# A change to a kernel

A Trainium2 kernel in raw Bass. Each change is traced through the code before it is run; then its result is given, and at the end why.

## The inputs

From the reference program:

~~~python
kernel_name = 'mk_prb_d2_jaxref_r8_184e05'
~~~

The reference program's inputs, by name, type and shape:

~~~text
L0_attn_h_t: float32 [8, 1024, 128]
L0_attn_W_DQ: float32 [128, 32]
L0_attn_b_DQ: float32 [32]
L0_attn_W_UQ: float32 [32, 1024]
L0_attn_b_UQ: float32 [1024]
L0_attn_W_DKV: float32 [128, 32]
L0_attn_b_DKV: float32 [32]
L0_attn_W_UK: float32 [32, 1024]
L0_attn_b_UK: float32 [1024]
L0_attn_W_UV: float32 [32, 1024]
L0_attn_b_UV: float32 [1024]
L0_attn_W_QR: float32 [32, 256]
L0_attn_b_QR: float32 [256]
L0_attn_W_KR: float32 [128, 32]
L0_attn_b_KR: float32 [32]
L0_attn_W_O: float32 [1024, 128]
L0_attn_b_O: float32 [128]
L0_ffn_router_w: float32 [8, 128]
L0_ffn_w_gate: float32 [8, 256, 128]
L0_ffn_w_up: float32 [8, 256, 128]
L0_ffn_w_down: float32 [8, 128, 256]
L1_attn_qkv_w: float32 [384, 128]
L1_attn_qkv_b: float32 [384]
L1_attn_proj_w: float32 [128, 128]
L1_attn_proj_b: float32 [128]
L1_ffn_router_weight: float32 [8, 128]
L1_ffn_router_bias: float32 [8]
L1_ffn_gate_up_proj: float32 [8, 512, 128]
L1_ffn_gate_up_proj_bias: float32 [8, 512]
L1_ffn_down_proj: float32 [8, 128, 256]
L1_ffn_down_proj_bias: float32 [8, 128]
~~~

## The kernel

This version passes the check below. Parts that the changes do not touch are left out, as marked.

~~~python
from contextlib import ExitStack
import numpy as np
import concourse.bass as bass
from concourse import mybir
F32 = mybir.dt.float32
F32R = mybir.dt.float32r
ALU = mybir.AluOpType
ACT = mybir.ActivationFunctionType
X = mybir.AxisListType.X
P = 128
BATCH = 8
SEQ = 1024
NT = SEQ // P
D = 128
BANK = 512
HALVES = SEQ // BANK
LN_EPS = 1e-5
H0, DK, DC, DR = 8, 128, 32, 32
KD = DC + DR
SCALE = 1.0 / float(np.sqrt(DK + DR))
QUAD = P // DC
QUADS = H0 // QUAD
GROUPS = QUADS * NT
TILES = GROUPS * QUAD
# ... lines 25 to 34 left out
GATES_STEP = QUAD + NT * QUAD + 3
UNIT_STEP = STEPS + T_LAG
NORM_STATS = 8
NORM_VAR = 13
# ... lines 39 to 42 left out
E, F = 8, 256
FH = F // P
UNITS = E * FH * HALVES
# ... lines 46 to 49 left out
EARLY_UNITS = 4
# ... lines 51 to 57 stand in the diff
FLOW_VALUES = 15
FLOW_KV = 19
# ... lines 60 to 69 stand in the diff
    quad, s = divmod(w, QUAD + NT * QUAD)
    if not 0 <= w < STEPS:
        return None, None
    return (quad * QUAD + s, None) if s < QUAD else (None, quad * NT * QUAD + s - QUAD)
# ... lines 74 to 79 stand in the diff
    def at(self, b, k):
        return k if b is None else b.times(self.per) + (self.start + k)
# ... lines 82 to 88 left out
def two_layer_kernel(nc, ins, out):
    with ExitStack() as ctx:
        def sb(name, shape, dt=F32):
            return ctx.enter_context(nc.sbuf_tensor(name, shape, dt))
        def signal(name, per=0, start=0):
            return Signal(ctx.enter_context(nc.semaphore(name)), per, start)
        x_in = sb("x_in", [P, NT, D])
        x_mid = sb("x_mid", [P, NT, D])
# ... lines 97 to 105 left out
        probs = sb("probs", [P, 3, SEQ])
# ... lines 107 to 117 left out
        weighted = room[:, 3 * SEQ:5 * SEQ].rearrange("p (n c) -> p n c", n=NT)
        tmp = room[:, 5 * SEQ:6 * SEQ].rearrange("p (n c) -> p n c", n=NT)
        v_comp = room[:, 6 * SEQ:7 * SEQ].rearrange("p (n c) -> p n c", n=NT)
        q_normT = room[:, 7 * SEQ:8 * SEQ]
        heads_out, heads_outT = tmp, room[:, 6 * SEQ:7 * SEQ]
        flow_q, flow_k, flow_v = qkv[:, :, 0:D], qkv[:, :, D:2 * D], qkv[:, :, 2 * D:3 * D]
        def heads(x):
            return x.rearrange("p n (h d) -> p n h d", d=D1)
        def per_head(x):
            return x.rearrange("p (n h) -> p n h", n=NT).unsqueeze(3).to_broadcast([P, NT, H1, D1])
        sums_eps = latent[:, :, :].rearrange("p n c -> p (n c)")
        inv_flow = sb("inv_flow", [P, 2, NT * H1])
        conserved = weighted[:, 0:2, D:2 * D]
        sink_alloc = weighted[:, 2, D:2 * D]
        source_exp = weighted[:, 3, D:2 * D]
# ... lines 133 to 135 left out
        gate_w = sb("gate_w", [P, NT, E])
        r_a, r_b, r_c, r_d, r_e = (sb(f"r_{c}", [P, NT, E]) for c in "abcde")
# ... lines 138 to 155 stand in the diff
        ones = ones_column[:, :].to_broadcast([P, P])
# ... lines 157 to 163 left out
        b_dkv = sb("b_dkv", [P, DC])
        w_o = sb("w_o", [P, QUADS, D])
        b_o = sb("b_o", [P, D])
        w_gate_up = [sb(f"w_gate_up{l}", [P, E * FH, 2, P]) for l in range(2)]
        w_down = [sb(f"w_down{l}", [P, E * FH, D]) for l in range(2)]
        w_router = [sb(f"w_router{l}", [P, E]) for l in range(2)]
# ... lines 170 to 180 stand in the diff
            v = room[0:parts, take[0]:take[0] + n]
# ... lines 182 to 192 left out
        b_o_in = prep(P, D)
        ps = ctx.enter_context(nc.psum_tensor("ps", [P, 8, BANK], F32))
        def banks(a, n=2):
            return ps[:, a:a + n, :].rearrange("p a b -> p (a b)")
        weights_in = signal("weights_in")
        pool_consts = signal("pool_consts")
# ... lines 199 to 201 left out
        x_loaded = signal("x_loaded", 16, start=16)
# ... lines 203 to 210 stand in the diff
        normT_ready = signal("normT_ready", 4, start=2)
# ... lines 212 to 225 left out
        low_copied = signal("low_copied", TILES)
        high_copied = signal("high_copied", TILES)
# ... lines 228 to 232 left out
        o_added = signal("o_added", GROUPS)
        x_high_ready = signal("x_high_ready", 2)
        x_low_ready = signal("x_low_ready", 2)
        w_high_ready = signal("w_high_ready", 2 * E * FH)
        w_low_ready = signal("w_low_ready", 2 * E * FH)
        logits_mm = signal("logits_mm", 2)
# ... lines 239 to 259 stand in the diff
        qk_ready = signal("qk_ready", 1)
        sums_mm = signal("sums_mm", 2)
        sums2_taken = signal("sums2_taken", 1)
# ... lines 263 to 269 stand in the diff
        flow_act = signal("flow_act", 2)
        v_ready = signal("v_ready", 1)
# ... lines 272 to 277 left out
        proj_mm = signal("proj_mm", 2)
        proj_added = signal("proj_added", 2)
        loads = [
            (uq_T, "UQ_T"), (uk_T, "UK_T"), (uv_T, "UV_T"), (wo_heads, "W_O"), (b_uv, "b_UV"), (dq_T, "DQ_T"),
            (b_dq1, "b_DQ1"), (q_rope, "Q_rope"), (w_k[:, :], "W_K"), (b_k[:, :], "b_K"), (w_dkv[:, :], "W_DKV"),
# ... lines 283 to 291 stand in the diff
        @block.sync
        def _(sp):
            for dst, name in loads:
                sp.dma_start(dst, ins[name]).then_inc(weights_in.sem, 16)
            for dst, name, n in rows:
                sp.dma_start(dst[:, 0:n], ins[name].partition_broadcast(P)).then_inc(weights_in.sem, 16)
            sp.dma_start(x_in[:, :, :], ins["x"][0, :, :].rearrange("(n p) d -> p n d", p=P)
                         ).then_inc(x_loaded.sem, 16)
            sp.sem_inc(y_stored.sem, 1)
            with sp.Fori(0, BATCH) as index:
                b = Sequence(sp, index)
# ... lines 303 to 330 stand in the diff
            nc.gpsimd.affine_select(out=earlier[:, :, :], in_=earlier[:, :, :], compare_op=ALU.is_ge, fill=0.0,
                                    base=-1, pattern=[[1, E], [-1, E]], channel_multiplier=0
                                    ).then_inc(pool_consts.sem, 1)
            def inverse_deviation(b, k):
                pool.wait_ge(var_ready.sem, var_ready.at(b, k))
                nc.gpsimd.tensor_tensor(rstd[:, :], var_eps[:, :], minus_half[:, :], ALU.pow
                                        ).then_inc(rstd_ready.sem, 1)
# ... lines 338 to 392 stand in the diff
            for l in range(2):
                nc.scalar.mul(w_down[l][:, :, :], w_down[l][:, :, :], 0.5).then_inc(prep_act.sem, 1)
            def copy_xT(b, l, before, bank):
                for c in range(2):
                    act.wait_ge(normT_ready.sem, normT_ready.at(b, before + c + 1))
                    nc.scalar.copy(xT[l][:, c * BANK:(c + 1) * BANK], ps[:, bank + c, :]).then_inc(xT_ready.sem, 1)
            def router_exp(b, k):
# ... lines 400 to 412 stand in the diff
                                     bias=b_k[KD:P, :])
                nc.scalar.activation(keys[0:KD, :], banks(6)[0:KD, :], ACT.Identity, bias=b_k[0:KD, :]
# ... lines 415 to 417 left out
            with act.Fori(0, BATCH) as index:
# ... lines 419 to 423 left out
                def split_high(l):
# ... lines 425 to 428 left out
# ... lines 429 to 435 stand in the diff
                    t = use_of(w - T_LAG)[1]
                    if t is not None:
                        act.wait_ge(pT_low.sem, pT_low.at(b, t + 1))
                        if t >= 2 * QUAD:
                            act.wait_ge(u_ready.sem, u_ready.at(b, t // QUAD - 1))
                        nc.scalar.copy(probsT[:, t % (2 * QUAD), 0:BANK], ps[:, 4, :]).then_inc(low_copied.sem, 1)
# ... lines 442 to 444 left out
                    if t is not None:
# ... lines 446 to 451 left out
                        nc.scalar.activation(probs[:, t % 3, :], banks(2 * (t % 2)), ACT.Exp,
                                             bias=neg_max[:, t % 4:t % 4 + 1],
                                             accum_out=row_sum[:, g % 2, t % QUAD:t % QUAD + 1]
# ... lines 455 to 462 stand in the diff
                        if g >= 2:
                            act.wait_ge(u_scaled.sem, u_scaled.at(b, g - 1))
                        nc.scalar.copy(scale_sb[:, g % 2, :], ps[:, 6 + g % 2, P:2 * P]).then_inc(scale_ready.sem, 1)
                for w in range(UNIT_STEP):
                    attention_step(w)
                    if w == STEPS - 1:
                        split_high(0)
                        split_weights_high(0, 0)
# ... lines 471 to 511 stand in the diff
                    if u >= 2:
                        act.wait_ge(g_free.sem, g_free.at(b, UNITS + u - 1))
                    nc.scalar.activation(ffn_t[:, u % 2, :], ffn_g[u % 4], ACT.Tanh, scale=0.5 * ALPHA
# ... lines 515 to 519 left out
                    if u == FLOW_ALLOC:
                        act.wait_ge(conserved_ready.sem, conserved_ready.at(b, 1))
                        nc.scalar.activation(sink_alloc, conserved[:, 0, :], ACT.Tanh, scale=0.5
                                             ).then_inc(flow_act.sem, 1)
                        nc.scalar.activation(source_exp, conserved[:, 1, :], ACT.Exp).then_inc(flow_act.sem, 1)
                    if u == FLOW_HEADS - 1:
                        for c in range(2):
                            act.wait_ge(headsT_mm.sem, headsT_mm.at(b, c + 1))
                            nc.scalar.copy(heads_outT[:, c * BANK:(c + 1) * BANK], ps[:, 6 + c, :]
# ... lines 529 to 535 stand in the diff
# ... lines 536 to 585 left out
            with dve.Fori(0, BATCH) as index:
# ... lines 587 to 650 left out
                def route_four():
# ... lines 652 to 665 left out
                    link(nc.vector.tensor_reduce(r_s1[:, :], r_e[:, :, :], X, ALU.add))
                    link(nc.vector.reciprocal(r_s1[:, :], r_s1[:, :]))
# ... lines 668 to 679 stand in the diff
                    nc.vector.tensor_tensor(x_low, xT[l][:, :], x_high.bitcast(F32), ALU.subtract
                                            ).then_inc(x_low_ready.sem, 1)
                def split_weights_low(l, f):
                    dve.wait_ge(w_high_ready.sem, w_high_ready.at(b, l * E * FH + f + 1))
                    nc.vector.tensor_tensor(w_split[:, f % 4, 1, :],
                                            w_gate_up[l][:, f, :, :].rearrange("p a b -> p (a b)"),
                                            w_split[:, f % 4, 0, :].bitcast(F32), ALU.subtract
                                            ).then_inc(w_low_ready.sem, 1)
# ... lines 688 to 731 left out
                for w in range(UNIT_STEP):
# ... lines 733 to 751 left out
# ... lines 752 to 767 stand in the diff
                        if k == 0:
                            dve.wait_ge(x_loaded.sem, x_loaded.at(b, 16))
                        last = norm_stats(x_in, (2 * k, 2 * k + 1))
# ... lines 771 to 774 left out
                    if NORM_APPLY <= u < NORM_APPLY + NT // 2:
# ... lines 776 to 778 left out
# ... lines 779 to 788 stand in the diff
                dve.wait_ge(rstd_ready.sem, rstd_ready.at(b, 2))
                norm_apply(1, x_mid, range(NT))
# ... lines 791 to 805 left out
                def flow_step(u):
# ... lines 807 to 856 left out
                    if u == FLOW_OUT - 1:
                        for c in range(2):
                            dve.wait_ge(heads_mm.sem, heads_mm.at(b, c + 1))
                            half = slice(4 * c, 4 * c + 4)
                            nc.vector.tensor_tensor(heads(heads_out[:, half, :]),
                                                    ps[:, 6 + c, :].rearrange("p (n h d) -> p n h d", n=4, d=D1),
# ... lines 863 to 869 stand in the diff
                                x_mid[:, 4 * c:4 * c + 4, :], x_mid[:, 4 * c:4 * c + 4, :],
# ... lines 871 to 879 stand in the diff
                    dve.wait_ge(up_copied.sem, up_copied.at(b, u + 1))
                    nc.vector.tensor_scalar(ffn_u[u % 4], ffn_u[u % 4], 1.0 + LIMIT, 1.0 - LIMIT,
                                            ALU.min, ALU.max)
                    dve.wait_ge(tanh_done.sem, tanh_done.at(b, UNITS + u + 1))
                    nc.vector.scalar_tensor_tensor(ffn_g[u % 4], ffn_t[:, u % 2, :], 1.0, ffn_g[u % 4],
# ... lines 885 to 903 stand in the diff
            mm.then_inc(prep_mm.sem, 1)
# ... lines 905 to 927 left out
            def key_projection(b, before):
                pe.wait_ge(xT_ready.sem, xT_ready.at(b, before + 2))
                for c in range(HALVES):
                    mm = nc.tensor.matmul(ps[:, 6 + c, :], w_k[:, :], xT[0][:, c * BANK:(c + 1) * BANK],
                                          start=True, stop=True)
                mm.then_inc(k_proj.sem, 1)
            def router(b, l, bank, column):
                for n in range(NT):
# ... lines 936 to 953 stand in the diff
                    if u == 0:
                        pe.wait_ge(x_low_ready.sem, x_low_ready.at(b, l + 1))
                    if c == 0:
                        pe.wait_ge(w_low_ready.sem, w_low_ready.at(b, l * E * FH + f + 1))
                    half = slice(c * BANK, (c + 1) * BANK)
                    for k, bank in enumerate((u % 2, 2 + u % 2)):
                        for part, (h, tokens) in enumerate(((0, x_high), (0, x_low), (1, x_high))):
# ... lines 961 to 976 stand in the diff
                if l == 1:
                    for n in range(NT):
                        if n >= 2:
                            pe.wait_ge(z_ready.sem, z_ready.at(b, n - 1))
                        nc.tensor.matmul(ps[:, 6 + n % 2, 0:3 * D], xT[1][:, n * P:(n + 1) * P], w_qkv[:, :],
# ... lines 982 to 1004 stand in the diff
                b = Sequence(pe, index)
                def scores(t):
# ... lines 1007 to 1016 left out
                    mm.then_inc(scores_ready.sem, 1)
                def transpose_probs(t):
                    pe.wait_ge(exp_done.sem, exp_done.at(b, t + 1))
                    for c, (copied, done) in enumerate(((low_copied, pT_low), (high_copied, pT_high))):
                        if t >= 1:
# ... lines 1022 to 1029 stand in the diff
                                                     probs[:, t % 3, k * P:(k + 1) * P], ident[:, :])
                        mm.then_inc(done.sem, 1)
                def values(g, i):
                    if i == 0:
                        pe.wait_ge(low_copied.sem, low_copied.at(b, (g + 1) * QUAD))
# ... lines 1035 to 1058 left out
                def attention_step(w):
# ... lines 1060 to 1071 left out
                    if w == 0:
# ... lines 1073 to 1075 left out
                        mm.then_inc(latent_mm.sem, 1)
                        router(b, 0, 5, NT * DC)
                    if t is not None:
                        scores(t)
# ... lines 1080 to 1089 stand in the diff
                    for i in range(4):
# ... lines 1091 to 1100 left out
                def flow_step(u):
# ... lines 1102 to 1138 left out
                    if u == FLOW_HEADS:
                        for n in range(NT):
                            if n % 4 == 0:
                                pe.wait_ge(heads_ready.sem, heads_ready.at(b, n // 4 + 1))
                            mm = nc.tensor.transpose(ps[:, 6 + n // 4, (n % 4) * P:(n % 4 + 1) * P],
                                                     heads_out[:, n, :], ident[:, :])
                            if n % 4 == 3:
                                mm.then_inc(headsT_mm.sem, 1)
# ... lines 1147 to 1154 stand in the diff
                        pe.wait_ge(qnT_ready.sem, qnT_ready.at(b, 2))
# ... lines 1156 to 1158 left out
                pe.wait_ge(proj_added.sem, proj_added.at(b, 2))
                key_projection(b, 2)
def kernel(**inputs):
    import concourse.bacc as _bacc
    from concourse.bass_utils import run_bass_kernel_spmd as _run
    def get(name):
        return np.asarray(inputs[name])
# ... lines 1166 to 1169 left out
    a0, a1, f0, f1 = "L0_attn_", "L1_attn_", "L0_ffn_", "L1_ffn_"
# ... lines 1171 to 1176 left out
    def down(w):
        return w.transpose(2, 0, 1).reshape(FH, P, E, D).transpose(1, 2, 0, 3).reshape(P, E * FH, D)
    def column(bias):
        return bias.reshape(E * FH, P).T
    arrays = {
# ... lines 1182 to 1199 left out
        "down1": down(get(f1 + "down_proj")),
# ... lines 1201 to 1211 stand in the diff
    arrays = {f"in_{k}": np.ascontiguousarray(v) for k, v in arrays.items()}
# ... lines 1213 to 1219 left out
~~~

## The check

Each version is built for the chip and then run in the instruction-level simulator with its race detector on. The run must end, and the outputs must be finite and agree with the reference within bounds. A version can fail by a data race, a semaphore race, a deadlock, NaN or inf, wrong values, a read of memory that it has not written, or a refusal by the build. The simulator fills memory that was never written with NaN and refuses most reads of bytes that still belong to an earlier tile.

## Change 1, to the kernel above

~~~diff
--- before.py
+++ after.py
@@ -51,7 +51,6 @@
 FLOW_SIGMOID = 0
 FLOW_SUMS = 4
 FLOW_WEIGHTS = (3, 4, 5, 6, 7, 8)
-FLOW_BIAS = 22
 FLOW_SUMS2 = 11
 FLOW_CONSERVED = (10, 11, 12, 13)
 FLOW_ALLOC = 14
@@ -60,10 +59,11 @@
 FLOW_OUT = 22
 FLOW_HEADS = 25
 FLOW_PROJ = 28
-DOWN_LAG = 4
+PAIRS = UNITS // 2
+DOWN_LAG = 2
+H_SLOTS = 8
 DVE_STEPS = 50
 DVE_STEPS_BEFORE = 2
-POOL_STEPS = 2 * E + UNITS // 2
 def step_of(t):
     return t + (t // (NT * QUAD) + 1) * QUAD
 def use_of(w):
@@ -74,6 +74,10 @@
 def group_at(w, lag):
     t = use_of(w - lag)[1]
     return t // QUAD if t is not None and t % QUAD == QUAD - 1 else None
+def unit(u):
+    return 2 * (u // 4) + u % 2, (u // 2) % 2
+def split_used(f):
+    return 4 * (f // 2) + 2 + f % 2 + 1
 class Signal:
     def __init__(self, sem, per, start):
         self.sem, self.per, self.start = sem, per, start
@@ -138,18 +142,16 @@
         rank = sb("rank", [P, NT, E])
         top1, top2, r_s1, r_s2 = (sb(f"top_{c}", [P, NT]) for c in "abcd")
         r_exp = sb("r_exp", [P, 2, NT, E])
-        gate_wT = sb("gate_wT", [E, SEQ])
-        gate_rows = sb("gate_rows", [P, E // 4, SEQ])
-        gate_bc = sb("gate_bc", [P, 2, SEQ])
+        gate_wT = sb("gate_wT", [DC + 1, SEQ])
         ffn_t = sb("ffn_t", [P, 2, BANK])
         ffn_g3, ffn_u4 = sb("ffn_g3", [P, 3, BANK]), sb("ffn_u4", [P, 4, BANK])
         ffn_g = [ffn_g3[:, i, :] for i in range(3)] + [out_room[:, :, :, :].rearrange("p a b c -> p (a b c)")]
         ffn_u = [ffn_u4[:, i, :] for i in range(4)]
-        ffn_h4 = sb("ffn_h4", [P, BANK])
-        ffn_gu = sb("ffn_gu", [P, 2, BANK])
-        pair_a, pair_b = (t[:, 0, :].rearrange("p (n e j) -> p n e j", n=NT, e=E) for t in (ffn_t, ffn_gu))
-        y_T = probs[:, 0, :]
-        ffn_h = [probs[:, slot, c * BANK:(c + 1) * BANK] for slot in (0, 2) for c in range(2)] + [ffn_h4[:, :]]
+        ffn_h4 = sb("ffn_h4", [P, 4, BANK])
+        pair_b4 = sb("pair_b4", [P, BANK])
+        pair_a, pair_b = (t.rearrange("p (n e j) -> p n e j", n=NT, e=E) for t in (ffn_t[:, 0, :], pair_b4[:, :]))
+        ffn_h = [probs[:, slot, c * BANK:(c + 1) * BANK] for slot in (0, 2) for c in range(2)
+                 ] + [ffn_h4[:, i, :] for i in range(4)]
         x_norm = [probs[:, l + 1, :].rearrange("p (n d) -> p n d", d=D) for l in range(2)]
         ident = sb("ident", [P, P])
         ones_column = sb("ones", [P, 1])
@@ -170,11 +172,10 @@
         b_router = sb("b_router", [P, E])
         b_gate = sb("b_gate", [P, E * FH])
         b_up = sb("b_up", [P, E * FH])
-        b_down = sb("b_down", [E, D])
+        b_rows = sb("b_rows", [DC + 1, D])
         w_qkv = sb("w_qkv", [P, 3 * D])
         b_qkv = sb("b_qkv", [P, 3 * D])
         w_proj = sb("w_proj", [P, D])
-        b_proj = sb("b_proj", [P, D])
         take = [0]
         def prep(parts, *shape):
             n = int(np.prod(shape))
@@ -203,8 +204,6 @@
         x_taken = signal("x_taken", 1)
         y_stored = signal("y_stored", 16, start=1)
         dve_step = signal("dve_step", DVE_STEPS, start=DVE_STEPS_BEFORE)
-        pool_step = signal("pool_step", POOL_STEPS)
-        pool_carrier = signal("pool_carrier")
         var_ready = signal("var_ready", 2, start=1)
         rstd_ready = signal("rstd_ready", 2, start=1)
         norm_ready = signal("norm_ready", 2 * NT, start=NT)
@@ -239,21 +238,18 @@
         shift_ready = signal("shift_ready", 3)
         r_exp_done = signal("r_exp_done", 3)
         gate_ready = signal("gate_ready", 2)
-        gateT_mm = signal("gateT_mm", 2)
-        gateT_ready = signal("gateT_ready", 2)
-        rows_ready = signal("rows_ready", 64)
+        gateT_mm = signal("gateT_mm", 1)
+        gateT_ready = signal("gateT_ready", 1)
         gu_ready = signal("gu_ready", 2 * UNITS)
         gate_lim = signal("gate_lim", UNITS)
         tanh_done = signal("tanh_done", 2 * UNITS)
         gate_copied = signal("gate_copied", UNITS)
         up_copied = signal("up_copied", UNITS)
         g_free = signal("g_free", 2 * UNITS)
-        gu_done = signal("gu_done", UNITS + UNITS // 2)
-        h_ready = signal("h_ready", 2 * UNITS)
-        down_done = signal("down_done", 2 * UNITS)
-        yT_ready = signal("yT_ready", 4)
-        y_mm = signal("y_mm", 4)
-        y_added = signal("y_added", 4, start=1)
+        h_ready = signal("h_ready", UNITS + UNITS // 2)
+        h_odd = signal("h_odd", UNITS // 2)
+        down_done = signal("down_done", 2 * PAIRS)
+        y_added = signal("y_added", 2 * PAIRS, start=1)
         qkv_mm = signal("qkv_mm", NT)
         z_ready = signal("z_ready", NT)
         sig_tanh = signal("sig_tanh", 1)
@@ -263,7 +259,6 @@
         inv_flow_ready = signal("inv_flow_ready", 1)
         weighted_q = signal("weighted_q", 1)
         weighted_k = signal("weighted_k", 1)
-        bias_added = signal("bias_added", 1)
         qnT_mm = signal("qnT_mm", 2)
         qnT_ready = signal("qnT_ready", 2)
         conserved_ready = signal("conserved_ready", 1)
@@ -283,9 +278,9 @@
             (w_gate_up[0][:, :, :, :], "gate_up0"), (w_down[0][:, :, :], "down0"),
             (w_router[0][:, :], "router0"), (w_qkv[:, :], "W_QKV"), (w_proj[:, :], "W_PROJ"),
             (w_gate_up[1][:, :, :, :], "gate_up1"), (w_down[1][:, :, :], "down1"),
-            (w_router[1][:, :], "router1"), (b_gate[:, :], "b_gate"), (b_up[:, :], "b_up"), (b_down[:, :], "b_down"),
+            (w_router[1][:, :], "router1"), (b_gate[:, :], "b_gate"), (b_up[:, :], "b_up"), (b_rows[:, :], "b_rows"),
         ]
-        rows = [(b_dkv, "b_DKV", DC), (b_o_in, "b_O", D), (b_qkv, "b_QKV", 3 * D), (b_proj, "b_PROJ", D),
+        rows = [(b_dkv, "b_DKV", DC), (b_o_in, "b_O", D), (b_qkv, "b_QKV", 3 * D),
                 (b_router, "b_ROUTER", E)]
         ALL_WEIGHTS = 16 * (len(loads) + len(rows))
         block = ctx.enter_context(nc.Block())
@@ -303,28 +298,26 @@
                 sp.wait_ge(x_taken.sem, x_taken.at(b, 1))
                 sp.dma_start(x_in[:, :, :], ins["x"][bass.ds(sp.snap((index + 1) % BATCH), 1), :, :].rearrange("a (n p) d -> p (a n) d", p=P)
                              ).then_inc(x_loaded.sem, 16)
-                for l in range(2):
-                    sp.wait_ge(gateT_ready.sem, gateT_ready.at(b, l + 1))
-                    for g in range(E // 4):
-                        sp.dma_start(gate_rows[0:97:32, g, :], gate_wT[4 * g:4 * g + 4, :]).then_inc(rows_ready.sem, 16)
-                sp.wait_ge(y_added.sem, y_added.at(b, 4))
+                sp.wait_ge(proj_added.sem, proj_added.at(b, 2))
+                sp.wait_ge(y_added.sem, y_added.at(b, 2 * PAIRS))
                 sp.dma_start(out[bass.ds(index, 1), :, :].rearrange("a (n p) d -> p (a n) d", p=P), x_mid[:, :, :]
                              ).then_inc(y_stored.sem, 16)
             sp.wait_ge(y_stored.sem, y_stored.per * BATCH + 1)
         @block.gpsimd
         def _(pool):
             nc.gpsimd.memset(minus_half[:, :], -0.5).then_inc(pool_consts.sem, 1)
+            nc.gpsimd.memset(gate_wT[:, :], 1.0).then_inc(pool_consts.sem, 1)
             nc.gpsimd.memset(ident[:, :], 0.0).then_inc(pool_consts.sem, 1)
             nc.gpsimd.memset(ones_column[:, :], 1.0).then_inc(pool_consts.sem, 1)
             nc.gpsimd.memset(same_head[:, :, :], 1.0).then_inc(pool_consts.sem, 1)
             nc.gpsimd.memset(earlier[:, :, :], 1.0).then_inc(pool_consts.sem, 1)
-            pool.wait_ge(pool_consts.sem, 5)
+            pool.wait_ge(pool_consts.sem, 6)
             nc.gpsimd.affine_select(out=ident[:, :], in_=ident[:, :], compare_op=ALU.not_equal, fill=1.0, base=0,
                                     pattern=[[-1, P]], channel_multiplier=1).then_inc(pool_consts.sem, 1)
             nc.gpsimd.affine_select(out=same_head[:, :, :], in_=same_head[:, :, :], compare_op=ALU.is_ge, fill=0.0,
                                     base=0, pattern=[[-D1, H1], [0, D1]], channel_multiplier=1
                                     ).then_inc(pool_consts.sem, 1)
-            pool.wait_ge(pool_consts.sem, 7)
+            pool.wait_ge(pool_consts.sem, 8)
             nc.gpsimd.affine_select(out=same_head[:, :, :], in_=same_head[:, :, :], compare_op=ALU.is_ge, fill=0.0,
                                     base=D1 - 1, pattern=[[D1, H1], [0, D1]], channel_multiplier=-1
                                     ).then_inc(pool_consts.sem, 1)
@@ -338,55 +331,23 @@
             inverse_deviation(None, 1)
             with pool.Fori(0, BATCH) as index:
                 b = Sequence(pool, index)
-                steps = 0
-                for l in range(2):
-                    if l == 1:
-                        inverse_deviation(b, 2)
-                    for u in range(UNITS):
-                        e, c = u // (FH * HALVES), u % HALVES
-                        if u == 0 or (u % (FH * HALVES) == 2 and e + 1 < E):
-                            to = 0 if u == 0 else e + 1
-                            if u == 0:
-                                pool.wait_ge(rows_ready.sem, rows_ready.at(b, 32 * (l + 1)))
-                            else:
-                                pool.wait_ge(h_ready.sem, h_ready.at(b, l * UNITS + u))
-                            pool.sem_inc(pool_carrier.sem, 1)
-                            nc.gpsimd.partition_broadcast(
-                                gate_bc[:, to % 2, :], gate_rows[32 * (to % 4):32 * (to % 4) + 1, to // 4, :]
-                            ).then_inc(pool_step.sem, 1)
-                            steps += 1
-                            pool.wait_ge(pool_step.sem, pool_step.at(b, steps))
-                        if l == 1 and u % 2 == 1:
-                            if u >= 3:
-                                pool.wait_ge(h_ready.sem, h_ready.at(b, UNITS + u - 1))
-                            pool.wait_ge(g_free.sem, g_free.at(b, UNITS + u + 1))
-                            nc.gpsimd.tensor_tensor(ffn_gu[:, 1, :], ffn_g[u % 4], ffn_u[u % 4], ALU.mult
-                                                    ).then_inc(pool_step.sem, 1)
-                            steps += 1
-                            pool.wait_ge(pool_step.sem, pool_step.at(b, steps))
-                        else:
-                            pool.wait_ge(gu_done.sem, gu_done.at(b, u + 1 if l == 0 else UNITS + u // 2 + 1))
-                        if u >= 5:
-                            pool.wait_ge(down_done.sem, down_done.at(b, l * UNITS + u - 4))
-                        nc.gpsimd.tensor_tensor(ffn_h[u % 5], ffn_gu[:, u % 2, :],
-                                                gate_bc[:, e % 2, c * BANK:(c + 1) * BANK], ALU.mult
-                                                ).then_inc(h_ready.sem, 1)
-                        if l == 0 and u == NORM_VAR + 1:
-                            inverse_deviation(b, 1)
-                        if l == 1 and u == FLOW_WEIGHTS[4]:
-                            pool.wait_ge(inv_flow_ready.sem, inv_flow_ready.at(b, 1))
-                            nc.gpsimd.tensor_tensor(heads(weighted[:, :, D:2 * D]), heads(flow_k),
-                                                    per_head(inv_flow[:, 1, :]), ALU.mult).then_inc(weighted_k.sem, 1)
-                        if l == 1 and u == FLOW_BIAS:
-                            pool.wait_ge(norm_ready.sem, norm_ready.at(b, 2 * NT))
-                            nc.gpsimd.tensor_tensor(x_mid[:, :, :], x_mid[:, :, :],
-                                                    b_proj[:, :].unsqueeze(1).to_broadcast([P, NT, D]), ALU.add
-                                                    ).then_inc(bias_added.sem, 1)
-                        if l == 1 and u == FLOW_VALUES:
-                            pool.wait_ge(flow_act.sem, flow_act.at(b, 2))
-                            nc.gpsimd.tensor_tensor(heads(v_comp), heads(flow_v), per_head(source_exp), ALU.mult
-                                                    ).then_inc(v_ready.sem, 1)
-                assert steps == POOL_STEPS, steps
+                inverse_deviation(b, 1)
+                inverse_deviation(b, 2)
+                for u in range(UNITS):
+                    if u % 2 == 1:
+                        pool.wait_ge(g_free.sem, g_free.at(b, UNITS + u + 1))
+                        if u >= H_SLOTS:
+                            pool.wait_ge(down_done.sem, down_done.at(b, PAIRS + (u - H_SLOTS) // 2 + 1))
+                        nc.gpsimd.tensor_tensor(ffn_h[u % H_SLOTS], ffn_g[u % 4], ffn_u[u % 4], ALU.mult
+                                                ).then_inc(h_odd.sem, 1)
+                    if u == FLOW_WEIGHTS[4]:
+                        pool.wait_ge(inv_flow_ready.sem, inv_flow_ready.at(b, 1))
+                        nc.gpsimd.tensor_tensor(heads(weighted[:, :, D:2 * D]), heads(flow_k),
+                                                per_head(inv_flow[:, 1, :]), ALU.mult).then_inc(weighted_k.sem, 1)
+                    if u == FLOW_VALUES:
+                        pool.wait_ge(flow_act.sem, flow_act.at(b, 2))
+                        nc.gpsimd.tensor_tensor(heads(v_comp), heads(flow_v), per_head(source_exp), ALU.mult
+                                                ).then_inc(v_ready.sem, 1)
         @block.scalar
         def _(act):
             act.wait_ge(weights_in.sem, ALL_WEIGHTS)
@@ -400,13 +361,9 @@
                 act.wait_ge(shift_ready.sem, shift_ready.at(b, k + 1))
                 src = r_c if k == 1 else r_a
                 nc.scalar.activation(r_exp[:, k % 2, :, :], src[:, :, :], ACT.Exp).then_inc(r_exp_done.sem, 1)
-            def copy_gatesT(b, l):
-                act.wait_ge(gateT_mm.sem, gateT_mm.at(b, l + 1))
-                nc.scalar.copy(gate_wT[:, :], banks(4)[0:E, :]).then_inc(gateT_ready.sem, 1)
-            def experts_out(b, l):
-                for c in range(HALVES):
-                    act.wait_ge(down_done.sem, down_done.at(b, (l + 1) * UNITS))
-                    nc.scalar.copy(y_T[:, c * BANK:(c + 1) * BANK], ps[:, 4 + c, :]).then_inc(yT_ready.sem, 1)
+            def copy_gatesT(b):
+                act.wait_ge(gateT_mm.sem, gateT_mm.at(b, 1))
+                nc.scalar.copy(gate_wT[0:E, :], banks(4)[0:E, :]).then_inc(gateT_ready.sem, 1)
             def make_keys_high(b):
                 act.wait_ge(k_proj.sem, k_proj.at(b, 1))
                 nc.scalar.activation(probs[KD:P, 1, :].bitcast(F32R), banks(6)[KD:P, :], ACT.Identity,
@@ -429,7 +386,8 @@
                     nc.scalar.copy(x_high, xT[l][:, :]).then_inc(x_high_ready.sem, 1)
                 def split_weights_high(l, f):
                     if l == 1 or f >= 4:
-                        act.wait_ge(gu_ready.sem, gu_ready.at(b, l * UNITS + (f - 3) * HALVES))
+                        used = (l * UNITS + split_used(f - 4)) if f >= 4 else split_used(E * FH + f - 4)
+                        act.wait_ge(gu_ready.sem, gu_ready.at(b, used))
                     nc.scalar.copy(w_split[:, f % 4, 0, :], w_gate_up[l][:, f, :, :].rearrange("p a b -> p (a b)")
                                    ).then_inc(w_high_ready.sem, 1)
                 def attention_step(w):
@@ -455,8 +413,6 @@
                                              ).then_inc(exp_done.sem, 1)
                     if w in ROUTER_EXP_STEPS:
                         router_exp(b, ROUTER_EXP_STEPS.index(w))
-                    if w == GATES_STEP + 1:
-                        copy_gatesT(b, 0)
                     g = group_at(w, SCALES_LAG)
                     if g is not None:
                         act.wait_ge(u_ready.sem, u_ready.at(b, g + 1))
@@ -471,41 +427,40 @@
                     if w == STEPS:
                         split_weights_high(0, 1)
                 for u in range(UNITS):
-                    if u % HALVES == 0 and u // HALVES + 2 < E * FH:
-                        split_weights_high(0, u // HALVES + 2)
+                    if u % 2 == 0 and u // 2 + 2 < E * FH:
+                        split_weights_high(0, u // 2 + 2)
                     act.wait_ge(gu_ready.sem, gu_ready.at(b, u + 1))
                     if u >= 2:
                         act.wait_ge(g_free.sem, g_free.at(b, u - 1))
                     nc.scalar.activation(ffn_t[:, u % 2, :], ps[:, u % 2, :], ACT.Tanh, scale=0.5
                                          ).then_inc(tanh_done.sem, 1)
                     attention_step(UNIT_STEP + u)
-                    if u in (UNITS - 3, UNITS - 1):
-                        split_weights_high(1, (u - UNITS + 3) // 2)
-                experts_out(b, 0)
+                    if u >= UNITS - 2:
+                        split_weights_high(1, u - UNITS + 2)
                 copy_xT(b, 1, 0, 4)
                 split_high(1)
                 split_weights_high(1, 2)
                 router_exp(b, 2)
                 def copies(u):
                     if u >= 4 and u % 2 == 0:
-                        act.wait_ge(gu_done.sem, gu_done.at(b, UNITS + (u - 4) // 2 + 1))
+                        act.wait_ge(h_ready.sem, h_ready.at(b, UNITS + (u - 4) // 2 + 1))
                     elif u >= 4:
-                        act.wait_ge(h_ready.sem, h_ready.at(b, UNITS + u - 3))
+                        act.wait_ge(h_odd.sem, h_odd.at(b, (u - 4) // 2 + 1))
                     act.wait_ge(gu_ready.sem, gu_ready.at(b, UNITS + u + 1))
-                    f = u // HALVES
+                    f = unit(u)[0]
                     nc.scalar.activation(ffn_g[u % 4], ps[:, u % 2, :], ACT.Identity,
                                          bias=b_gate[:, f:f + 1]).then_inc(gate_copied.sem, 1)
                     nc.scalar.activation(ffn_u[u % 4], ps[:, 2 + u % 2, :], ACT.Identity,
                                          bias=b_up[:, f:f + 1]).then_inc(up_copied.sem, 1)
                 for u in range(EARLY_UNITS):
                     copies(u)
-                copy_gatesT(b, 1)
+                copy_gatesT(b)
                 act.wait_ge(z_ready.sem, z_ready.at(b, NT))
                 nc.scalar.activation(qkv[:, :, 0:2 * D], qkv[:, :, 0:2 * D], ACT.Tanh, scale=0.5
                                      ).then_inc(sig_tanh.sem, 1)
                 for u in range(UNITS):
-                    if u % HALVES == 0 and u // HALVES + 3 < E * FH:
-                        split_weights_high(1, u // HALVES + 3)
+                    if u % 2 == 0 and u // 2 + 3 < E * FH:
+                        split_weights_high(1, u // 2 + 3)
                     if u >= EARLY_UNITS:
                         copies(u)
                     act.wait_ge(gate_lim.sem, gate_lim.at(b, u + 1))
@@ -529,7 +484,6 @@
                                            ).then_inc(headsT_ready.sem, 1)
                     if u == NEXT_TRANSPOSE + 1:
                         copy_xT(b, 0, 2, 6)
-                experts_out(b, 1)
                 make_keys_high(b)
         @block.vector
         def _(dve):
@@ -668,12 +622,18 @@
                     nc.vector.tensor_tensor(gate_w[:, :, :], r_e[:, :, :], wide(r_s1[:, :]), ALU.mult
                                             ).then_inc(gate_ready.sem, 1)
                     yield
-                def experts_add(l):
-                    for c in range(2):
-                        dve.wait_ge(y_mm.sem, y_mm.at(b, 2 * l + c + 1))
-                        nc.vector.tensor_tensor(
-                            x_mid[:, 4 * c:4 * c + 4, :], x_mid[:, 4 * c:4 * c + 4, :],
-                            ps[:, c, :].rearrange("p (n d) -> p n d", d=D), ALU.add).then_inc(y_added.sem, 1)
+                def expert_add(l, p):
+                    e, c = divmod(p, 2)
+                    dve.wait_ge(gate_ready.sem, gate_ready.at(b, l + 1))
+                    dve.wait_ge(down_done.sem, down_done.at(b, l * PAIRS + p + 1))
+                    if p >= 2:
+                        dve.wait_ge(y_added.sem, y_added.at(b, l * PAIRS + p - 1))
+                    for i in range(4):
+                        n = 4 * c + i
+                        last = nc.vector.scalar_tensor_tensor(
+                            x_mid[:, n, :], ps[:, 4 + p % 2, i * D:(i + 1) * D], gate_w[:, n, e:e + 1],
+                            x_mid[:, n, :], ALU.mult, ALU.add)
+                    last.then_inc(y_added.sem, 1)
                 route = route_two()
                 def split_low(l):
                     dve.wait_ge(x_high_ready.sem, x_high_ready.at(b, l + 1))
@@ -752,16 +712,20 @@
                     if w == GATES_STEP:
                         assert next(route, "end") == "end"
                 for u in range(UNITS):
-                    if u % HALVES == 1 and u // HALVES + 2 < E * FH:
-                        split_weights_low(0, u // HALVES + 2)
+                    if u % 2 == 1 and u // 2 + 2 < E * FH:
+                        split_weights_low(0, u // 2 + 2)
                     dve.wait_ge(tanh_done.sem, tanh_done.at(b, u + 1))
                     nc.vector.scalar_tensor_tensor(ffn_g[u % 3], ffn_t[:, u % 2, :], 1.0, ps[:, u % 2, :],
                                                    ALU.add, ALU.mult).then_inc(g_free.sem, 1)
                     dve.wait_ge(g_free.sem, g_free.at(b, u + 1))
-                    if u >= 2:
-                        dve.wait_ge(h_ready.sem, h_ready.at(b, u - 1))
-                    nc.vector.tensor_tensor(ffn_gu[:, u % 2, :], ffn_g[u % 3], ps[:, 2 + u % 2, :], ALU.mult
-                                            ).then_inc(gu_done.sem, 1)
+                    if u >= H_SLOTS:
+                        dve.wait_ge(down_done.sem, down_done.at(b, (u - H_SLOTS) // 2 + 1))
+                    nc.vector.tensor_tensor(ffn_h[u % H_SLOTS], ffn_g[u % 3], ps[:, 2 + u % 2, :], ALU.mult
+                                            ).then_inc(h_ready.sem, 1)
+                    if u % 2 == 1 and u >= 3:
+                        if u == 3:
+                            dve.wait_ge(o_added.sem, o_added.at(b, GROUPS - 2))
+                        expert_add(0, (u - 3) // 2)
                     attention_step(UNIT_STEP + u)
                     if NORM_STATS <= u < NORM_STATS + NT // 2:
                         k = u - NORM_STATS
@@ -779,10 +743,9 @@
                         norm_apply(0, x_in, (2 * k, 2 * k + 1))
                 split_weights_low(1, 0)
                 split_weights_low(1, 1)
-                dve.wait_ge(o_added.sem, o_added.at(b, GROUPS))
-                experts_add(0)
+                expert_add(0, PAIRS - 1)
                 for c in range(2):
-                    dve.wait_ge(y_added.sem, y_added.at(b, c + 1))
+                    dve.wait_ge(y_added.sem, y_added.at(b, PAIRS - 1 + c))
                     last = norm_stats(x_mid, range(4 * c, 4 * c + 4))
                 link(last, aggregates_next=True)
                 norm_variance()
@@ -863,7 +826,7 @@
                                                     per_head(sink_alloc)[:, half, :, :], ALU.mult
                                                     ).then_inc(heads_ready.sem, 1)
                     if u == FLOW_PROJ - 1:
-                        dve.wait_ge(bias_added.sem, bias_added.at(b, 1))
+                        dve.wait_ge(y_added.sem, y_added.at(b, PAIRS + (u - 3) // 2 + 1))
                         for c in range(2):
                             dve.wait_ge(proj_mm.sem, proj_mm.at(b, c + 1))
                             nc.vector.tensor_tensor(
@@ -871,9 +834,8 @@
                                 ps[:, 6 + c, :].rearrange("p (n d) -> p n d", d=D), ALU.add
                             ).then_inc(proj_added.sem, 1)
                 for u in range(UNITS):
-                    f = u // HALVES
-                    if u % HALVES == 1 and f + 3 < E * FH:
-                        split_weights_low(1, f + 3)
+                    if u % 2 == 1 and u // 2 + 3 < E * FH:
+                        split_weights_low(1, u // 2 + 3)
                     dve.wait_ge(gate_copied.sem, gate_copied.at(b, u + 1))
                     nc.vector.tensor_scalar(ffn_g[u % 4], ffn_g[u % 4], LIMIT, None, ALU.min
                                             ).then_inc(gate_lim.sem, 1)
@@ -885,19 +847,22 @@
                                                    ALU.add, ALU.mult).then_inc(g_free.sem, 1)
                     if u % 2 == 0:
                         dve.wait_ge(g_free.sem, g_free.at(b, UNITS + u + 1))
-                        if u >= 2:
-                            dve.wait_ge(h_ready.sem, h_ready.at(b, UNITS + u - 1))
-                        nc.vector.tensor_tensor(ffn_gu[:, 0, :], ffn_g[u % 4], ffn_u[u % 4], ALU.mult
-                                                ).then_inc(gu_done.sem, 1)
+                        if u >= H_SLOTS:
+                            dve.wait_ge(down_done.sem, down_done.at(b, PAIRS + (u - H_SLOTS) // 2 + 1))
+                        nc.vector.tensor_tensor(ffn_h[u % H_SLOTS], ffn_g[u % 4], ffn_u[u % 4], ALU.mult
+                                                ).then_inc(h_ready.sem, 1)
+                    if u % 2 == 1 and u >= 3:
+                        if u == FLOW_PROJ + 1:
+                            dve.wait_ge(proj_added.sem, proj_added.at(b, 2))
+                        expert_add(1, (u - 3) // 2)
                     flow_step(u)
-                dve.wait_ge(proj_added.sem, proj_added.at(b, 2))
-                experts_add(1)
+                expert_add(1, PAIRS - 1)
                 make_keys()
                 assert count[0] == DVE_STEPS, count[0]
         @block.tensor
         def _(pe):
             pe.wait_ge(weights_in.sem, ALL_WEIGHTS)
-            pe.wait_ge(pool_consts.sem, 9)
+            pe.wait_ge(pool_consts.sem, 10)
             for h in range(H0):
                 mm = nc.tensor.matmul(ps[0:DC + 1, 0, h * DC:(h + 1) * DC], uq_T[:, h, :], uk_T[:, h, :],
                                       start=True, stop=True)
@@ -936,18 +901,18 @@
                     mm = nc.tensor.matmul(ps[:, bank, column + n * E:column + (n + 1) * E],
                                           xT[l][:, n * P:(n + 1) * P], w_router[l][:, :], start=True, stop=True)
                 mm.then_inc(logits_mm.sem, 1)
-            def gates_transpose(b, l):
-                pe.wait_ge(gate_ready.sem, gate_ready.at(b, l + 1))
+            def gates_transpose(b):
+                pe.wait_ge(gate_ready.sem, gate_ready.at(b, 2))
                 for n in range(NT):
                     mm = nc.tensor.transpose(ps[0:E, 4 + n // 4, (n % 4) * P:(n % 4 + 1) * P], gate_w[:, n, :],
                                              ident[:, :])
                 mm.then_inc(gateT_mm.sem, 1)
             def experts(b, l, beside):
                 def gate_up(u):
-                    f, c = u // HALVES, u % HALVES
+                    f, c = unit(u)
                     if u >= 2:
                         if l == 0:
-                            pe.wait_ge(gu_done.sem, gu_done.at(b, u - 1))
+                            pe.wait_ge(h_ready.sem, h_ready.at(b, u - 1))
                         else:
                             pe.wait_ge(gate_copied.sem, gate_copied.at(b, u - 1))
                             pe.wait_ge(up_copied.sem, up_copied.at(b, u - 1))
@@ -961,16 +926,21 @@
                             mm = nc.tensor.matmul(ps[:, bank, :], w_split[:, f % 4, h, k * P:(k + 1) * P],
                                                   tokens[:, half], start=(part == 0), stop=(part == 2))
                     mm.then_inc(gu_ready.sem, 1)
-                def down(u):
-                    f, c = u // HALVES, u % HALVES
-                    pe.wait_ge(h_ready.sem, h_ready.at(b, l * UNITS + u + 1))
-                    nc.tensor.matmul(ps[:, 4 + c, :], w_down[l][:, f, :], ffn_h[u % 5], start=(l == 0 and f == 0),
-                                     stop=(f == E * FH - 1)).then_inc(down_done.sem, 1)
-                def down_biases():
-                    pe.wait_ge(gateT_ready.sem, gateT_ready.at(b, 2))
-                    for c in range(HALVES):
-                        nc.tensor.matmul(ps[:, 4 + c, :], b_down[:, :], gate_wT[:, c * BANK:(c + 1) * BANK],
-                                         start=True, stop=False)
+                def down(p):
+                    e, c = divmod(p, 2)
+                    if l == 0:
+                        pe.wait_ge(h_ready.sem, h_ready.at(b, 2 * p + 2))
+                    else:
+                        pe.wait_ge(h_ready.sem, h_ready.at(b, UNITS + p + 1))
+                        pe.wait_ge(h_odd.sem, h_odd.at(b, p + 1))
+                    if p >= 2:
+                        pe.wait_ge(y_added.sem, y_added.at(b, l * PAIRS + p - 1))
+                    for i in range(4):
+                        for k in range(FH):
+                            mm = nc.tensor.matmul(ps[:, 4 + p % 2, i * D:(i + 1) * D],
+                                                  ffn_h[(2 * p + k) % H_SLOTS][:, i * P:(i + 1) * P],
+                                                  w_down[l][:, FH * e + k, :], start=(k == 0), stop=(k == FH - 1))
+                    mm.then_inc(down_done.sem, 1)
                 if l == 0:
                     pe.wait_ge(low_copied.sem, low_copied.at(b, TILES))
                     pe.wait_ge(high_copied.sem, high_copied.at(b, TILES))
@@ -982,23 +952,15 @@
                                          start=True, stop=True).then_inc(qkv_mm.sem, 1)
                         if 3 <= n < 3 + EARLY_UNITS:
                             gate_up(n - 3)
-                    gates_transpose(b, 1)
+                    gates_transpose(b)
+                    pe.wait_ge(gateT_ready.sem, gateT_ready.at(b, 1))
                 for u in range(UNITS + DOWN_LAG):
                     if u < UNITS and not (l == 1 and u < EARLY_UNITS):
                         gate_up(u)
-                    if l == 1 and u == DOWN_LAG:
-                        down_biases()
-                    if u >= DOWN_LAG:
-                        down(u - DOWN_LAG)
+                    if u >= DOWN_LAG and (u - DOWN_LAG) % 2 == 1:
+                        down((u - DOWN_LAG) // 2)
                     if u < UNITS:
                         beside(u)
-                for n in range(NT):
-                    if n % 4 == 0:
-                        pe.wait_ge(yT_ready.sem, yT_ready.at(b, 2 * l + n // 4 + 1))
-                    mm = nc.tensor.transpose(ps[:, n // 4, (n % 4) * P:(n % 4 + 1) * P], y_T[:, n * P:(n + 1) * P],
-                                             ident[:, :])
-                    if n % 4 == 3:
-                        mm.then_inc(y_mm.sem, 1)
             transpose_norm(None, 0, 6)
             key_projection(None, 0)
             with pe.Fori(0, BATCH) as index:
@@ -1022,8 +984,6 @@
                             pe.wait_ge(copied.sem, copied.at(b, t))
                         if t == 0 and c == 1:
                             pe.wait_ge(latent_ready.sem, latent_ready.at(b, 1))
-                        if t == NT * QUAD:
-                            pe.wait_ge(gateT_ready.sem, gateT_ready.at(b, 1))
                         for i in range(4):
                             k = 4 * c + i
                             mm = nc.tensor.transpose(ps[:, 4 + c, i * P:(i + 1) * P],
@@ -1080,10 +1040,6 @@
                     t = use_of(w - T_LAG)[1]
                     if t is not None:
                         transpose_probs(t)
-                    if w == GATES_STEP:
-                        pe.wait_ge(low_copied.sem, low_copied.at(b, NT * QUAD))
-                        pe.wait_ge(high_copied.sem, high_copied.at(b, NT * QUAD))
-                        gates_transpose(b, 0)
                     g = group_at(w, OUTPUT_LAG)
                     if g is not None:
                         output(g)
@@ -1147,8 +1103,10 @@
                     if u == FLOW_PROJ:
                         pe.wait_ge(headsT_ready.sem, headsT_ready.at(b, 2))
                         for n in range(NT):
+                            nc.tensor.matmul(ps[:, 6 + n // 4, (n % 4) * D:(n % 4 + 1) * D],
+                                             heads_outT[:, n * P:(n + 1) * P], w_proj[:, :], start=True, stop=False)
                             mm = nc.tensor.matmul(ps[:, 6 + n // 4, (n % 4) * D:(n % 4 + 1) * D],
-                                                  heads_outT[:, n * P:(n + 1) * P], w_proj[:, :], start=True, stop=True)
+                                                  gate_wT[:, n * P:(n + 1) * P], b_rows[:, :], start=False, stop=True)
                             if n % 4 == 3:
                                 mm.then_inc(proj_mm.sem, 1)
                     if u == NEXT_TRANSPOSE:
@@ -1201,11 +1159,11 @@
         "router1": get(f1 + "router_weight").T,
         "b_gate": column(gu_b[:, 0:F]),
         "b_up": column(gu_b[:, F:2 * F]),
-        "b_down": get(f1 + "down_proj_bias"),
+        "b_rows": np.concatenate([get(f1 + "down_proj_bias"), np.zeros((DC - E, D), np.float32),
+                                  get(a1 + "proj_b")[None, :]], axis=0),
         "b_DKV": get(a0 + "b_DKV"),
         "b_O": get(a0 + "b_O"),
         "b_QKV": get(a1 + "qkv_b"),
-        "b_PROJ": get(a1 + "proj_b"),
         "b_ROUTER": get(f1 + "router_bias"),
     }
     nc = _bacc.Bacc("TRN2", target_bir_lowering=False, num_devices=1)
~~~

### Trace

1. Hunks in order.
- Constants: `PAIRS = 16`, `DOWN_LAG = 2`, `H_SLOTS = 8`, `unit(u)`, `split_used(f)`; `FLOW_BIAS` and `POOL_STEPS` go.
- SBUF: `gate_rows`, `gate_bc`, `ffn_gu`, `y_T`, `b_proj` go; `gate_wT` becomes [33, 1024]; `ffn_h4` has four slots; `pair_b4` and `b_rows` are new.
- Semaphores: `h_ready` 48 per batch, `h_odd` 16, `down_done` 32, `y_added` 32; `gateT_*` 1.
- Sync: gate-row DMAs go; the store waits on `proj_added` and `y_added`.
- Pool: one more memset; odd layer-1 units write `ffn_h`.
- Scalar: `experts_out` goes; split waits and unit order change.
- Vector: `expert_add` applies the gate from PSUM banks 4/5 into `x_mid`.
- Tensor: `down(p)` gives token-major output; both biases join the projection.

2. Unit order. `unit` gives u=0..3 as (f,c) = (0,0),(1,0),(0,1),(1,1); u=31 is (15,1). Pair p covers units 2p and 2p+1, with f=2e, 2e+1 and one c, where `e, c = divmod(p, 2)`. `down` uses `w_down[l][:, FH * e + k, :]` with `ffn_h[(2 * p + k) % H_SLOTS]`, so k matches f. Output rows are tokens of block 4c+i, which is the `x_mid[:, n, :]` that is updated. The gate is linear, so applying it after the down matmul keeps the value.

3. Weight-split slots. Does `split_weights_high` overwrite a slot early? f is last used by unit 4(f//2)+2+f%2; `split_used(0)=3`, `split_used(1)=4`, `split_used(12)=27`, `split_used(15)=32` are exactly the counts after that unit. Layer 0: f=2m+1 has its low part at Vector u=4m-1, and PE needs it at u=4m+1. Layer 1: it comes at u=4m-3. At ACT u=10, f=8 waits for unit 10; PE needs the copies of unit 8, issued by ACT at u=8. No cycle.

4. `ffn_h` slots. Unit 8 writes slot 0 after `down_done` 1, the read of units 0 and 1; unit 31 waits for pair 11, units 22 and 23. Layer 1 starts after `expert_add(0, PAIRS - 1)` waited for pair 15. Slots 0..3 alias probs slots 0 and 2: in layer 0 PE waits for both copies of all 64 tiles before `gate_up`, so probs transposes precede `gu_ready`, `tanh_done` and the write. `x_norm[1]` is probs slot 2, written after pair 15 and transposed before layer-1 `gate_up`. This holds.

5. `ffn_g`/`ffn_u` reuse in layer 1. `copies(4)` waits for `h_ready` 33 (unit 0), `copies(5)` for `h_odd` 1 (unit 1). Removing `experts_out` leaves `copies(0)` behind `copy_xT(b, 1, 0, 4)`, which needs the norm after all layer-0 adds. Closed by `act.wait_ge(normT_ready.sem, ...)`.

6. PSUM banks 4/5. `down(p)` writes 4+p%2; for p>=2 it waits `y_added.at(b, l * PAIRS + p - 1)`, pair p-2 read. Layer-0 p=0,1 follow `low_copied`/`high_copied`; layer-1 p=0,1 follow `gateT_ready`. Each column group does k=0 and k=1 before the next `start=True`; the Trainium skill (PSUM page) says such a start clears bits of the bank and not data, so finished columns stay. The projection does the same: start, then the bias matmul at once.

7. Lag cycles. PE `down(p)` sits at u=2p+3 and Vector `expert_add(l, p)` at the same u. `down(p)` needs units 2p, 2p+1, produced three and two trips earlier. Vector u=21 waits for PE's u=22, which needs copies of unit 20 and pair 9. ACT u=24 waits for PE's u=25, needing `down(11)`, units 22 and 23, already given tanh. Vector u=27 does `expert_add(1, 12)`, then waits for PE's u=28, needing copies of unit 26 and `headsT_ready`. All are available. Last: PE u=33 does `down(15)`; Vector adds pair 15 after its loop.

8. `x_mid` in layer 1. At u=27, `y_added.at(b, PAIRS + 13)` covers pairs 0..12, the ones issued. At u=29 `proj_added` 2 precedes pair 13. The store waits for both. `norm_stats` waits 15 and 16, the last pair of each half.

9. `x_mid` in layer 0. At u=3 only `o_added` 14 of 16 is waited for, and pair 1 at u=5 touches n=6,7, groups 14 and 15. Is that ordered? The add that raises `o_added` and its lag are left out. If it is on Vector before u=5, the wait `g_free.at(b, u + 1)` at u=5 is on a later instruction of the same queue, which the PSUM page calls strict FIFO, and so lies after it. If it is issued later, the sum commutes, but its ordering against pair 1 rests on unseen lines. Nothing printed shows a failure; the suspicion stays open.

10. Biases. `gate_wT` is memset to 1.0; ACT overwrites rows 0..7. Rows 8..31 of `b_rows` are zeros, row 32 is proj_b: 8+24+1=33. PE waits `gateT_ready` before the main loop; ACT reaches `copy_gatesT` after `copies(0..3)`, whose units PE issued earlier. The next batch's rewrite follows `gateT_mm`, after PE's reads. Closed.

11. `pool_consts`: six memsets, two selects give 8, two more give 10; the printed waits 6, 8, 10 agree.

12. `scalar_tensor_tensor` takes one PSUM tensor, a [P,1] SBUF scalar and one SBUF tensor, all on 128 partitions; the one-PSUM-input rule holds. `gate_ready` orders the scalar. SBUF: 22.5 KiB per partition removed, about 10.5 KiB added, so space shrinks.

13. Batch boundary. Router writes bank 5 at w=0 of the next batch; pair 15 is read from bank 5. PE formerly waited `yT_ready`; after the experts the printed PE lines now have only `proj_added` and, in `key_projection`, `xT_ready` before the next batch. `y_added` has `start=1`, the form of a signal awaited at `at(b, 0)`; the old code also needed the final adds out of banks 0/1 before new scores. That wait, if present, lies in the lines left out and would cover bank 5 with the new count of 32. Printed lines alone do not decide it.

14. Weighing. Counts, slots, pairs and lags agree, and no certain fault was met. Riskiest is the bank 4/5 handover: within a batch it is closed by the `y_added` wait in `down`; across batches it is open, as is the `o_added` count. If either fails, a data race is the form it takes. A pass is the likelier forecast.

Verdict before the run: it passes the check (chance of passing: 70 in 100).

### Result

The version passed the check.

## Why change 1 passed

A near version failed with a data race:

~~~text
RaceCondition: Single-core race (core 0)
READ(x_mid) without proper synchronization with prior op WRITE(x_mid) which is DVE instruction #682, but this READ is only synchronized with DVE instructions through #679.
Prior Instruction I-7627 : DVE TensorScalarPtr wait:S[y_added]>=R[DVE_tmp_7624] out=[dt.float32@x_mid_set:[[1024, 128], [1, 128]]] in=[dt.float32@ps_set+2048:[[4096, 128], [1, 128]], dt.float32@gate_w_set+6:[[64, 128], [1, 1]], dt.float32@x_mid_set:[[1024, 128], [1, 128]]] op0=AluOpType.mult reverse0=False op1=AluOpType.add reverse1=False apply_transpose=False is_tensor_scalar_addr=False is_scalar_tensor_tensor=True is_tensor_tensor_scan=False negate_second_output=False 
[cut]
~~~

From that version to this one:

~~~diff
--- before.py
+++ after.py
@@ -827,4 +827,5 @@
                                                     ).then_inc(heads_ready.sem, 1)
                     if u == FLOW_PROJ - 1:
+                        dve.wait_ge(y_added.sem, y_added.at(b, PAIRS + (u - 3) // 2 + 1))
                         for c in range(2):
                             dve.wait_ge(proj_mm.sem, proj_mm.at(b, c + 1))
@@ -852,4 +853,6 @@
                                                 ).then_inc(h_ready.sem, 1)
                     if u % 2 == 1 and u >= 3:
+                        if u == FLOW_PROJ + 1:
+                            dve.wait_ge(proj_added.sem, proj_added.at(b, 2))
                         expert_add(1, (u - 3) // 2)
                     flow_step(u)
~~~

Layer 1 now updates `x_mid` in two ways on the Vector queue: `expert_add(1, p)` and the projection add inside `flow_step`. They meet at u=27 (`FLOW_PROJ - 1`). That trip issues `expert_add(1, 12)`, which writes `x_mid` n=0..3, and then the projection add reads the same half for c=0.

The line that keeps this right is `dve.wait_ge(y_added.sem, y_added.at(b, PAIRS + (u - 3) // 2 + 1))`: 16+12+1=29, so layer-1 pairs 0..12 have completed.

The near version lacks it. Its prior write I-7627 has `gate_w_set+6` (e=6, n=0) and `ps_set+2048` (bank 4), which is pair 12, i=0. The read is ordered only through #679, short of #682. The message is cut before naming the reader; it is likely the projection add for c=0.

The rule comes from the message and agrees with the Trainium skill (VectorE page), which says queue order and the drain do not make a same-engine read-after-write safe.

The second differing wait, `proj_added.at(b, 2)` at u=29, puts pair 13 (c=1) after the projection's writes to n=4..7. What happens without only that wait is not run.

On a chip. No chip run of this version is shown, and a pass in the simulator leaves that open.

The trace in hindsight. The forecast was right. Step 8 decided it: it counts pairs 0..12 before the projection add and puts `proj_added` 2 before pair 13, though it does not say why a same-engine wait is needed.

Step 14 ranks "the bank 4/5 handover" as riskiest, while the near run broke at `x_mid`.

Step 12 is false in "22.5 KiB per partition removed": 8+8+4+2+0.5+0.5 (`gate_rows`, `gate_bc`, `ffn_gu`, old `ffn_h4`, `b_proj`, `b_down`) is 23 KiB, against 10.5 added. The space still shrinks.

Steps 9 and 13 rested on left-out lines. The pass settles both doubts for the simulator: no race on `o_added` 14 of 16, none on banks 4/5 across batches.

To carry over. When an accumulation into a buffer is spread over a loop that also holds another read-modify-write of that buffer, check at each hand-over for a semaphore wait on the last write or on a later compute instruction of its engine, or for an explicit drain, even when both run on the Vector engine.
